# A change to a kernel

A Trainium2 kernel in Tile. Each change is traced through the code before it is run; then its result is given, and at the end why.

## The inputs

The reference program's inputs, by name, type and shape:

~~~text
x: float32 [4, 512, 512]
ctx_2048: float32 [4, 1024, 512]
mask_BxS2_bk0: bool [4, 1024]
g_xattn: float32 [2]
g_ffn: float32 [2]
L0_ffn_router_w: float32 [8, 512]
L0_ffn_wg: float32 [8, 512, 512]
L0_ffn_wu: float32 [8, 512, 512]
L0_ffn_wd: float32 [8, 512, 512]
L1_xattn_Wq: float32 [512, 512]
L1_xattn_bq: float32 [512]
L1_xattn_Wk: float32 [512, 512]
L1_xattn_bk: float32 [512]
L1_xattn_Wv: float32 [512, 512]
L1_xattn_bv: float32 [512]
L1_xattn_Wo: float32 [512, 512]
L1_xattn_bo: float32 [512]
L1_ffn_w1: float32 [8, 512, 2048]
L1_ffn_b1: float32 [8, 2048]
L1_ffn_w2: float32 [8, 2048, 512]
L1_ffn_b2: float32 [8, 512]
~~~

## The kernel

This version passes the check below. Parts that the changes do not touch are left out, as marked.

~~~python
from contextlib import ExitStack
import concourse.bass as bass
import concourse.tile as tile
from concourse import mybir
from concourse.masks import make_identity
from concourse._compat import with_exitstack
FP = mybir.dt.float32
BF = mybir.dt.bfloat16
F8 = mybir.dt.float8e4
U8 = mybir.dt.uint8
U32 = mybir.dt.uint32
AF = mybir.ActivationFunctionType
ALU = mybir.AluOpType
AX = mybir.AxisListType
PSUM = bass.MemoryType.PSUM
P = 128
# ... lines 17 to 47 left out
):
    nc = tc.nc
    B, S, D = x.shape
    M = mem.shape[1]
    E = wgT.shape[0]
    F = w1.shape[2]
    NT = S // P
    NK = D // P
    NM = M // P
    NF = F // P
    NH = 16
    HD = D // NH
    CAP = S // E
    HALF = 512
    def pool(stack, name, bufs=1, side=None, space=None):
        kw = {"name": name, "bufs": bufs}
        if side is not None:
            kw["side"] = side
        if space is not None:
            kw["space"] = space
        return stack.enter_context(tc.tile_pool(**kw))
# ... lines 69 to 72 left out
    ident_bf = const.tile([P, P], BF, tag="ident_bf", name="ident_bf")
# ... lines 74 to 79 left out
    for e in range(E):
        nc.gpsimd.memset(iota_e[:, e : e + 1], float(e))
    xs = []
    for b in range(B):
# ... lines 84 to 107 left out
    def ln_part(b, j, tag):
        if j == 0:
            mv_of[b] = stat.tile([P, NT, 2], FP, tag="mv", name=f"mv_{tag}_{b}", bufs=6)
        bn = stat.tile([P, 6], FP, tag="bn", name=f"bn_{tag}_{b}_{j}")
# ... lines 112 to 136 left out
    def ln_stats(b, tag, eng):
        mv = mv_of.pop(b)
        return mv[:, :, 0], rsqrt(mv[:, :, 1], NT, f"{tag}_{b}", eng)
# ... lines 140 to 149 left out
    NQ = B * NT
# ... lines 151 to 160 left out
    oh_all = sortp.tile([P, NQ, E], BF, tag="oh_all", name="oh_all")
# ... lines 162 to 166 left out
    earlier = sortp.tile([P, P], BF, tag="earlier", name="earlier")
# ... lines 168 to 172 left out
    ones_b = sortp.tile([P, P], BF, tag="ones_b", name="ones_b")
    nc.gpsimd.memset(ones_b, 1.0)
    room_e = sortp.tile([P, E], FP, tag="room_e", name="room_e")
    for e in range(E):
        nc.gpsimd.memset(room_e[:, e : e + 1], float(e * ROOM))
# ... lines 178 to 199 left out
    def place_of(n):
        return (n // NT + 1) % B, n % NT
    back_of = {}
    def fetch_row(back, b, j):
        t = ((b - 1) % B) * NT + j
# ... lines 205 to 209 left out
    def add_row(b, j, eng):
        xt = xs[b][:, j, :]
        eng.tensor_tensor(xt, xt, back_of.pop((b, j)), ALU.add)
# ... lines 213 to 221 left out
    memc = pool(late_stack, "memc")
# ... lines 223 to 226 left out
    def ln_tile(n, tag):
        b, j = place_of(n)
        bn = sst.tile([P, 6], FP, tag="bn", name=f"bn_{tag}_{n}")
        nc.vector.bn_stats(bn, xs[b][:, j, :])
        mv = sst.tile([P, 2], FP, tag="mv1", name=f"mv_{tag}_{n}")
        nc.vector.bn_aggr(mv, bn)
        ve = sst.tile([P, 1], FP, tag="ve1", name=f"ve_{tag}_{n}")
        nc.vector.tensor_scalar(ve, mv[:, 1:2], LN_EPS, None, ALU.add)
        lv = sst.tile([P, 1], FP, tag="lv1", name=f"lv_{tag}_{n}")
        nc.scalar.activation(lv, mv[:, 1:2], AF.Ln, bias=eps_t)
        r0 = sst.tile([P, 1], FP, tag="r01", name=f"r0_{tag}_{n}")
        nc.scalar.activation(r0, lv, AF.Exp, scale=-0.5)
        q0 = sst.tile([P, 1], FP, tag="q01", name=f"q0_{tag}_{n}")
        nc.vector.tensor_scalar(q0, r0, r0, ve, ALU.mult, ALU.mult)
        q1 = sst.tile([P, 1], FP, tag="q11", name=f"q1_{tag}_{n}")
        nc.vector.tensor_scalar(q1, q0, -0.5, 1.5, ALU.mult, ALU.add)
        rstd = sst.tile([P, 1], FP, tag=f"rs1{tag}", name=f"rstd_{tag}_{n}", bufs=4)
        nc.vector.tensor_scalar(rstd, q1, r0, None, ALU.mult)
        return mv, rstd
    def normalise_tile(dst, n, mv, rstd):
        b, j = place_of(n)
# ... lines 248 to 250 left out
    with ExitStack() as st:
        rawp = pool(st, "raw")
        wk = pool(st, "a_work", bufs=2)
        ps_s = pool(st, "a_ps_s", bufs=1, space=PSUM)
        ps_p = pool(st, "a_ps_p", bufs=2, space=PSUM)
        ps_1 = pool(st, "a_ps_1", bufs=1, space=PSUM)
        st.enter_context(
            tc.manual_schedule(engines={ET.PE, ET.Activation, ET.DVE, ET.Pool, ET.SP})
        )
        scale0 = 1.0 / float(D) ** 0.5
        mem_of, raw_of, asum_of, xn_of, xnT_of, pr_of, prT_of, s_of = (
# ... lines 262 to 265 left out
        def load_x(p):
            b = place_of(p * NT)[0]
            nc.sync.dma_start(out=xs[b], in_=x[b].rearrange("(t p) d -> p t d", p=P))
        def load_memT(p):
            b = place_of(p * NT)[0]
# ... lines 271 to 277 left out
        def load_first():
            b = place_of(0)[0]
# ... lines 280 to 284 left out
            t = memp.tile([P, NK, M], FP, tag="memT", name=f"memT_{b}", bufs=1)
            m = memp.tile([P, NM, D], FP, tag="mem", name=f"mem_{b}")
            nc.sync.dma_start(out=xs[b][:, 0, :], in_=x_0[:, 0, :])
            for h in range(M // HALF):
                for k in range(0, NK, 2):
                    nc.sync.dma_start(
                        out=t[:, k : k + 2, bass.ts(h, HALF)],
                        in_=memT_0[:, k : k + 2, bass.ts(h, HALF)],
# ... lines 293 to 300 left out
        def load_mem(p):
            b = place_of(p * NT)[0]
# ... lines 303 to 315 left out
        def set_valid(p):
# ... lines 317 to 320 left out
            else:
                junk = rawp.tile([P, NK * D], BF, tag="junk", name=f"junk_mk_{p}", bufs=1)
# ... lines 323 to 339 left out
        def weight_sum(q):
            asum = sst.tile([P, 1], FP, tag="asum", name=f"asum_{q}")
            junk = rawp.tile([P, NK * D], BF, tag="junk", name=f"junk_{q}", bufs=1)
            nc.scalar.activation(junk, raw_of[q], AF.Abs, accum_out=asum)
            asum_of[q] = asum
        def weight_scale(q):
            e, k = divmod(q, 3)
            tot = ps_1.tile([P, 512], FP, tag="tot", name=f"tot_{q}")
            nc.tensor.matmul(
                tot[:, 0:1], lhsT=ones, rhs=asum_of.pop(q), start=True, stop=True
# ... lines 350 to 359 left out
        def weight_store(q):
            e, k = divmod(q, 3)
            t = rawp.tile([P, NK * D], F8, tag="tern", name=f"t_{q}", bufs=3)
            nc.scalar.activation(t, raw_of.pop(q), AF.Copy, bias=-MAGIC, saturate=False)
# ... lines 364 to 371 left out
        def turn_x(n):
            xn = xn_of.pop(n)
            tp = ps_1.tile([P, NK, P], FP, tag="tpx", name=f"a_tp_{n}")
            for k in range(NK):
                nc.tensor.transpose(tp[:, k, :], xn[:, bass.ts(k, P)], ident)
            xnT = wk.tile([P, NK, P], FP, tag="xnT", name=f"a_xnT_{n}")
            nc.scalar.copy(xnT, tp)
            xnT_of[n] = xnT
        def scores(n):
            xnT, memT_t = xnT_of.pop(n), mem_of[n // NT][0]
            s_ps = ps_s.tile([P, M], FP, tag="s", name=f"a_s_{n}")
            for h in range(M // HALF):
                for k in range(NK):
                    nc.tensor.matmul(
                        s_ps[:, bass.ts(h, HALF)], lhsT=xnT[:, k, :],
                        rhs=memT_t[:, k, bass.ts(h, HALF)],
                        start=(k == 0), stop=(k == NK - 1),
                    )
            s_of[n] = s_ps
        def softmax(n):
# ... lines 392 to 394 left out
            nc.vector.tensor_tensor_reduce(
                out=pr, in0=s_of.pop(n), in1=bias, scale=scale0, scalar=-3.0e38,
# ... lines 397 to 403 left out
        def turn_p(n):
            pr = pr_of[n][0]
            prT = wk.tile([P, NM, P], FP, tag="prT", name=f"a_prT_{n}")
            for h in range(NM // 4):
                tp = ps_p.tile([P, 4, P], FP, tag="tp", name=f"a_tp2_{n}_{h}")
                for c in range(4):
                    nc.tensor.transpose(tp[:, c, :], pr[:, bass.ts(h * 4 + c, P)], ident)
                nc.scalar.copy(prT[:, bass.ts(h, 4), :], tp)
            prT_of[n] = prT
        def readout(n, between=None):
            prT, mem_t = prT_of.pop(n), mem_of[n // NT][1]
            o_ps = ps_1.tile([P, D], FP, tag="o", name=f"a_o_{n}")
            for c in range(NM):
# ... lines 417 to 420 left out
                if between is not None:
                    between(c)
            return o_ps
        def finish(n, o_ps):
            b, j = place_of(n)
            rr = sst.tile([P, 1], FP, tag="rr", name=f"a_rr_{n}")
            nc.vector.reciprocal(rr, pr_of.pop(n)[1])
# ... lines 428 to 432 left out
        def early_keys(ps, h, ks=range(NK)):
            for k in ks:
                nc.tensor.matmul(
                    ps[:, bass.ts(h, HALF)], lhsT=proj["k"][:, k, 0:P],
                    rhs=mem_of[B - 1][0][:, k, bass.ts(h, HALF)],
# ... lines 438 to 447 left out
        def route_2(n):
            xn, am = route_of[n]
            tp = ps_1.tile([P, NK, P], FP, tag="tpx", name=f"b_tp_{n}")
            for k in range(NK):
                nc.tensor.transpose(tp[:, k, :], xn[:, bass.ts(k, P)], ident)
            xnT = wk.tile([P, NK, P], FP, tag="bxnT", name=f"b_xnT_{n}", bufs=1)
            nc.scalar.copy(xnT, tp)
# ... lines 455 to 462 left out
            nc.vector.tensor_scalar(
                row[:, 0 : 2 * D].bitcast(BF), xn, -MAGIC, 127.0, ALU.add, ALU.min
# ... lines 465 to 488 left out
        def route_4(n):
# ... lines 490 to 504 left out
            else:
                total = sst.tile([P, E], BF, tag="oh_sum", name=f"b_ohsum_{n}")
# ... lines 507 to 520 left out
            row = route_of.pop(n)[1]
# ... lines 522 to 537 left out
        def warm(n, count):
            tot = ps_1.tile([P, 512], FP, tag="tot", name=f"tot_pe_{n}")
            for i in range(count):
                nc.tensor.matmul(
                    tot, lhsT=idle[:, 0:P], rhs=idle, start=(i == 0), stop=(i == count - 1)
                )
        idle = rawp.tile([P, 512], BF, tag="idle", name="idle_pe", bufs=1)
# ... lines 545 to 607 left out
        k0_ps = ps_s.tile([P, M], FP, tag="s", name="c_k_0")
# ... lines 609 to 616 left out
        v_all = memp.tile([P, NM, D], FP, tag="memT", name="c_v", bufs=1)
        acc_all = memp.tile([P, 4, 2, S], FP, tag="mem", name="c_acc")
        nc.scalar.activation(kT_all[:, 0, :], k0_ps, AF.Identity, bias=bk_t[:, 0:1])
    wk_t, wv_t, wq_t, wo_t = (proj[k] for k in "kvqo")
    memT_of = {0: mem_of[B - 1][0]}
    with ExitStack() as st:
        wk = pool(st, "b_work", bufs=2)
        wt_p = pool(st, "b_wt", bufs=3)
        ps_1 = pool(st, "b_ps_1", bufs=1, space=PSUM)
        ps_g = pool(st, "b_ps_g", bufs=2, space=PSUM)
        st.enter_context(
            tc.manual_schedule(engines={ET.PE, ET.Activation, ET.DVE, ET.Pool, ET.SP})
        )
        def small(shape, tag, dt=FP):
            return sortp.tile(shape, dt, tag=tag, name=f"b_{tag}")
        def per_tile(v):
            return v.unsqueeze(1).to_broadcast([P, NS, v.shape[-1]])
        def keys_0(o, n, ps, ks=range(NK)):
            for k in ks:
                nc.tensor.matmul(
                    ps, lhsT=wk_t[:, k, bass.ts(o, P)],
                    rhs=memT_of[0][:, k, bass.ts(n, HALF)],
                    start=(k == 0), stop=(k == NK - 1),
                )
            if k == NK - 1:
                nc.scalar.activation(
                    kT_all[:, o, bass.ts(n, HALF)], ps, AF.Identity, bias=bk_t[:, o : o + 1]
                )
        def values_0(c, ps, ks=range(NK)):
# ... lines 646 to 716 left out
        nc.vector.tensor_scalar(widx, expert, float(P), lane, ALU.mult, ALU.add)
# ... lines 718 to 738 left out
        def turn(src, tag, i, copy):
            tp = ps_1.tile([P, NK, P], BF, tag=f"t{tag[0]}", name=f"b_tp_{tag}_{i}")
            for k in range(NK):
                nc.tensor.transpose(tp[:, k, :], src[:, bass.ts(k, P)], ident_bf)
            dst = wk.tile([P, NK, P], BF, tag=tag, name=f"b_{tag}_{i}")
            copy(dst, tp)
            return dst
        def up(i):
            xT, w = xT_of.pop(i), wt_of[i]
            gu = []
            for m in range(2):
                ps = ps_g.tile([P, D], FP, tag=f"g{m}", name=f"b_g{m}_{i}")
# ... lines 751 to 768 left out
        def gate(i):
            r = h_of[i]
            h = wk.tile([P, D], FP, tag="h", name=f"b_h_{i}", bufs=3)
            nc.vector.tensor_tensor(h, gu_of.pop(i)[1], r, ALU.mult)
            hm = sst.tile([P, 1], FP, tag="hm", name=f"b_hm_{i}")
            nc.vector.tensor_reduce(hm, h, AX.X, ALU.max, apply_absolute_value=True)
            c1 = c_of.pop(i)
# ... lines 776 to 787 left out
        def whole_2(i):
            h, _ = h_of.pop(i)
            hi = wk.tile([P, D], BF, tag="hi", name=f"b_hi_{i}", bufs=3)
            nc.vector.tensor_scalar(hi, h, -MAGIC, 127.0, ALU.add, ALU.min)
            hi_of[i] = hi
        def down(i, hT, tag="y"):
# ... lines 794 to 796 left out
            w = wt_of.pop(i)
# ... lines 798 to 803 left out
        def store_y(i):
            y = wk.tile([P, D], FP, tag="y", name=f"b_ys_{i}", bufs=3)
            nc.scalar.activation(y, y_of.pop(i), AF.Copy, scale=cg_of.pop(i))
# ... lines 807 to 819 left out
            nc.vector.tensor_tensor(picked, ohs, per_tile(wsc[:, k]), ALU.mult)
            nc.vector.tensor_reduce(ws_all[:, k, :], picked, AX.X, ALU.add)
        mine = small([P, NQ, E], "mine")
        nc.vector.tensor_tensor(
            mine, oh_all, off.unsqueeze(1).to_broadcast([P, NQ, E]), ALU.mult
        )
        posf = small([P, NQ], "posf")
        nc.vector.tensor_reduce(posf, mine, AX.X, ALU.add)
        nc.vector.tensor_tensor(pos, posf, rank_all, ALU.add)
        terms_at = [0, 1, 2] + [i for i in range(4, NS) if i % 3]
        for i in range(-1, NS):
            if 3 <= i + 3 < NS:
                fetch(i + 3)
                fetch_w(i + 3)
            hT = None
            if 0 <= i - 3 < NS:
                hT = turn(hi_of.pop(i - 3), "hT", i - 3, nc.vector.tensor_copy)
            if 0 <= i - 4 < NS:
                store_y(i - 4)
            if 0 <= i - 2 < NS:
                whole_1(i - 2)
                whole_2(i - 2)
            if 0 <= i < NS:
                up(i)
                scales(i)
                square(i)
            if i + 1 < NS:
                row = row_of[i + 1][:, 0 : 2 * D].bitcast(BF)
                xT_of[i + 1] = turn(row, "xT", i + 1, nc.scalar.copy)
                if i == -1:
                    keys_0(1, 1, k_1b, range(2, NK))
            if i in terms_at:
                some_terms(terms_at.index(i))
            if hT is not None:
                down(i - 3, hT)
            if 0 <= i < NS:
                gate(i)
        i = NS - 1
        whole_1(i - 1)
        hT = turn(hi_of.pop(i - 2), "hT", i - 2, nc.scalar.copy)
        store_y(i - 3)
        k_2a = bank("g0", "k_2a")
        keys_0(2, 0, k_2a, range(0, 1))
        down(i - 2, hT)
        keys_0(2, 0, k_2a, range(1, 2))
        whole_1(i)
        whole_2(i - 1)
        whole_2(i)
        store_y(i - 2)
        hT = [
            turn(hi_of.pop(i - 1), "hT", i - 1, nc.vector.tensor_copy),
            turn(hi_of.pop(i), "xT", i, nc.vector.tensor_copy),
        ]
        down(i - 1, hT[0], "g1")
        down(i, hT[1], "g0")
        store_y(i - 1)
        store_y(i)
        keys_0(2, 0, k_2a, range(2, NK))
        keys_0(2, 1, bank("g1", "k_2b"))
        for j in range(NT):
            fetch_row(acc_all[:, j, 1, :], 0, j)
        def normal_0(j):
            mv, r0 = row_stats.pop(j)
            rstd = newton(mv[:, 1:2], r0, 1, f"c_{j}", nc.vector)
            nmr = stat.tile([P, 1], FP, tag="nmr1", name=f"nmr_r_{j}")
            nc.vector.tensor_scalar(nmr, mv[:, 0:1], rstd, -1.0, ALU.mult, ALU.mult)
            nc.scalar.activation(
                acc_all[:, j, 0, :], xs[0][:, j, :], AF.Identity, bias=nmr, scale=rstd
            )
        row_0(0)
        values_0(1, bank("y", "vp_1"))
        row_0(1)
        normal_0(0)
        values_0(2, bank("g0", "vp_2"))
        row_0(2)
        normal_0(1)
        row_0(3)
        normal_0(2)
        normal_0(3)
    sort_stack.close()
# ... lines 900 to 914 stand in the diff
        ET = mybir.EngineType
        st.enter_context(
            tc.manual_schedule(engines={ET.PE, ET.Activation, ET.DVE, ET.Pool})
        )
        NG = B * NK
        U = 16
        AHEAD = 21
        LAG = 4
        T0 = NG * U - AHEAD + 1
        R0 = T0 - 15
        ones_bf = big.tile([P, P], BF, tag="ones_bf", name="c_ones_bf")
        nc.gpsimd.memset(ones_bf, 1.0)
        pieces = []
        for i in range(2):
            t = big.tile([P, NT, 4, HD], BF, tag=f"pc{i}", name=f"c_pc_{i}")
            nc.gpsimd.memset(t, 0.0)
            pieces.append(t)
        kT_of = {g: kT_all[:, g % NK, :] for g in range(NG)}
        qT_of, oT_of = {}, {}
        mxn_of, mT_of, e_of, acc_of, ou_of, rec_of = {}, {}, {}, {}, {}, {}
        rstd_of, xn_of, xnT_of = {}, {}, {}
        o_bank = ps_o.tile([P, S], FP, tag="o", name="c_o")
        def load_memory(b):
            t = memc.tile([P, NK, M], FP, tag="memT", name=f"c_memT_{b}", bufs=1)
            nc.sync.dma_start(out=t, in_=memT[b].rearrange("(k p) m -> p k m", p=P))
            memT_of[b] = t
        def normal_act(tag, b, j):
            xn = wk.tile([P, D], FP, tag="xn", name=f"{tag}_xn_{b}_{j}")
            rstd, nmr = rstd_of[tag, b]
            nc.scalar.activation(
                xn, xs[b][:, j, :], AF.Identity, bias=nmr[:, j : j + 1],
                scale=rstd[:, j : j + 1],
            )
            return xn
        def row_scales(tag, b):
            mean, rstd = ln_stats(b, tag, nc.gpsimd)
            nmr = stat.tile([P, NT], FP, tag=f"nmr{tag}", name=f"nmr_{tag}_{b}", bufs=B - 1)
            nc.gpsimd.tensor_tensor(nmr, mean, rstd, ALU.mult)
            nc.gpsimd.tensor_scalar(nmr, nmr, -1.0, None, ALU.mult)
            rstd_of[tag, b] = rstd, nmr
        def normalise_q(b, j):
            if j == 0:
                xnT_of[b] = [
                    big.tile([P, 2, S], FP, tag="e", name=f"c_xnT_{b}_{i}", bufs=EB)
                    for i in range(2)
                ]
# ... lines 961 to 967 stand in the diff
                evacuate(i // by_act, xnT_of[b][i][:, :, bass.ts(j, P)], tp[:, 2 * i : 2 * i + 2, :])
# ... lines 969 to 975 stand in the diff
                        start=(k == 0), stop=(k == NK - 1),
                    )
                qT = big.tile([P, S], FP, tag="qT", name=f"c_qT_{b}_{o}", bufs=6)
                nc.vector.tensor_scalar(
                    qT, ps, bq_t[:, o : o + 1], scale1, ALU.add, ALU.mult
                )
                qT_of[b * NK + o] = qT
        open_of = {}
        def part(h):
            return range(NK) if h is None else range(2 * h, 2 * h + 2)
# ... lines 986 to 992 stand in the diff
                    ps, lhsT=wk_t[:, k, bass.ts(o, P)],
                    rhs=memT_of[b][:, k, bass.ts(n, HALF)],
                    start=(k == 0), stop=(k == NK - 1),
                )
            if h == 0:
                return
            del open_of["k", g, n]
            nc.scalar.activation(
                kT_of[g][:, bass.ts(n, HALF)], ps, AF.Identity, bias=bk_t[:, o : o + 1]
            )
# ... lines 1003 to 1009 stand in the diff
                nc.tensor.matmul(
                    ps, lhsT=memT_of[b][:, k, bass.ts(c, P)], rhs=wv_t[:, k, :],
                    start=(k == 0), stop=(k == NK - 1),
                )
            if h == 0:
                return
            del open_of["v", b, c]
# ... lines 1017 to 1023 stand in the diff
                        start=(o == 0), stop=(o == NK - 1),
                    )
                y = wk.tile([P, D], FP, tag="xn", name=f"c_y_{b}_{j}")
# ... lines 1027 to 1032 stand in the diff
            if t >= 0 and t < NG * U:
                g, k = divmod(t, U)
                c, p = divmod(k, 2)
                todo_t = (2 * p, 2 * p + 1) if t < T0 else range(4)
            u = t + AHEAD
            if u < NG * U:
                gs, ks = divmod(u, U)
                jn, ph = divmod(ks, 2)
                j, n = divmod(jn, 2)
                if ks == 0:
                    mxn_of[gs] = stat.tile(
# ... lines 1044 to 1063 stand in the diff
                    s_of[i], lhsT=qT_of[gs][r, bass.ts(j, P)],
                    rhs=kT_of[gs][r, bass.ts(n, HALF)], start=True, stop=True,
                )
            for i in todo_t:
                r = slice(i * HD, (i + 1) * HD)
                nc.tensor.matmul(
                    t_of[i], lhsT=kT_of[g][r, bass.ts(c, P)], rhs=qT_of[g][r, :],
                    start=False, stop=True,
                )
            for m, i in enumerate(todo_t):
                if m % 2 == 0:
                    e_of[t + m // 2] = e_t = big.tile(
                        [P, 2, S], FP, tag="e", name=f"c_e_{t + m // 2}", bufs=EB
                    )
                nc.scalar.activation(e_t[:, i % 2, :], t_of[i], AF.Exp)
            for i in todo_s:
# ... lines 1080 to 1085 stand in the diff
            nc.vector.tensor_reduce(mm, mxn, AX.X, ALU.max)
            nm = stat.tile([P, NT, 4], FP, tag="cnm", name=f"c_nm_{g}")
            nc.gpsimd.tensor_scalar(nm, mm, -1.0, None, ALU.mult)
            for i in range(3):
                nc.gpsimd.tensor_copy(pc[:, :, :, i], nm)
# ... lines 1091 to 1097 stand in the diff
                )
            mT = wk.tile([P, S], BF, tag="mT", name=f"c_mT_{g}")
            nc.scalar.copy(mT, tp.rearrange("p j q -> p (j q)"))
            mT_of[g] = mT
        def weigh(g, c, h):
            b, o = divmod(g, NK)
            hs = bass.ts(h, S // 2)
            for i in range(4):
                nc.tensor.matmul(
                    o_bank[i * HD : (i + 1) * HD, hs],
                    lhsT=v_all[:, c, bass.ts(o * 4 + i, HD)],
                    rhs=e_of[g * U + 2 * c + i // 2][:, i % 2, hs],
                    start=(c == 0 and h == 0), stop=(c == NM - 1 and h == 1),
                )
            if c == NM - 1 and h == 1:
                ou_of[g] = wk.tile([P, S], FP, tag="ou", name=f"c_ou_{g}", bufs=1)
                nc.scalar.copy(ou_of[g], o_bank)
        one_chain = [g for g in range(2, NG - 2) if g not in (3, 7, 11)]
        chains = []
        def add_chunks(t):
            g, k = divmod(t, U)
            c, p = divmod(k, 2)
            if c == 0 or (g == NG - 1 and c >= NM - 2):
                return
            if c == 4 and (g not in one_chain or p == 0):
                return
            eng = nc.vector if t >= T0 else nc.gpsimd
            h = 1 if g in one_chain else c // 4
            if c == 1 or c == 5 and g not in one_chain:
                turn = chains.count(p) % 2
                chains.append(p)
                acc = acc_all[:, 2 * turn + p]
                acc_of[g, h, p] = acc
                eng.tensor_tensor(acc, e_of[t - 2], e_of[t], ALU.add)
            else:
# ... lines 1133 to 1139 stand in the diff
                    (e_of[g * U + 2 * c], e_of[g * U + 2 * c + 1]) for c in (NM - 2, NM - 1)
                ]
            for n, term in enumerate(terms):
                for i in range(4):
                    nc.tensor.matmul(
                        ps[i * HD : (i + 1) * HD, :], lhsT=ones[:, 0:HD],
                        rhs=term[i // 2][:, i % 2, :],
                        start=(n == 0), stop=(n == len(terms) - 1),
                    )
            if h == 1 and g == NG - 1:
                return ps
            if h == 0 or g in one_chain:
                rec_of[g] = wk.tile([P, S], FP, tag="rec", name=f"c_rec_{g}", bufs=1)
                nc.scalar.copy(rec_of[g], ps)
            else:
                nc.vector.tensor_tensor(rec_of[g], rec_of[g], ps, ALU.add)
        def divide(g, q):
            rq = rec_of[g][:, bass.ts(q, P)]
            nc.vector.reciprocal(rq, rq)
            if q == NT - 1:
                oT = big.tile([P, S], FP, tag="oT", name=f"c_oT_{g}", bufs=5)
                eng = nc.vector if g == NG - 2 else nc.gpsimd
                eng.tensor_tensor(oT, ou_of.pop(g), rec_of[g], ALU.mult)
                oT_of[g] = oT
        out_of, tp_of = {}, {}
        def reuse_memory():
            t = memc.tile([P, 2, NK, D], FP, tag="memT", name="c_wo_d_w", bufs=1)
            nc.sync.dma_start(out=t[:, 0], in_=WoT.rearrange("(k p) o -> p k o", p=P))
            nc.sync.dma_start(
                out=t[:, 1], in_=w1[0, :, 0:D].rearrange("(k p) f -> p k f", p=P)
            )
            xt = w3p.tile([P, NK, B, S], FP, tag="w3", name="d_xnT")
            return t[:, 0], t[:, 1], xt
        def normal_d(b, j, mean, rstd):
            xn = wk.tile([P, D], FP, tag="xn", name=f"d_xn_{b}_{j}")
            nc.vector.tensor_scalar(
                xn, xs[b][:, j, :], mean, rstd, ALU.subtract, ALU.mult
# ... lines 1177 to 1183 stand in the diff
                return tp
            leave_d(tp, b, j, eng)
        def leave_d(tp, b, j, eng):
            dst = d_xnT[:, :, b, bass.ts(j, P)]
            if eng is nc.scalar:
                nc.scalar.copy(dst, tp)
            else:
                nc.vector.tensor_copy(dst, tp)
        def ln_last(j):
            bn = stat.tile([P, 6], FP, tag="bn", name=f"bn_e_{j}")
            nc.vector.bn_stats(bn, xs[B - 1][:, j, :])
            mv = stat.tile([P, 2], FP, tag="mv1", name=f"mv_e_{j}", bufs=4)
# ... lines 1196 to 1202 stand in the diff
                    start=(o == 0), stop=False,
                )
            out_of[j] = ps
        def out_end(j):
            nc.tensor.matmul(
                out_of[j], lhsT=oT_of[NG - 1][:, bass.ts(j, P)], rhs=wo_last[:, NK - 1, :],
                start=False, stop=True,
            )
            xt = xs[B - 1][:, j, :]
            nc.vector.scalar_tensor_tensor(
                xt, out_of.pop(j), gate_x1, xt, ALU.mult, ALU.add
            )
        def divide_last(j, ps):
            q = bass.ts(j, P)
            g = NG - 1
            if j == 0:
                oT_of[g] = big.tile([P, S], FP, tag="oT", name=f"c_oT_{g}", bufs=5)
            rq = rec_of[g][:, q]
            nc.vector.tensor_tensor(rq, rq, ps[:, q], ALU.add)
            nc.vector.reciprocal(rq, rq)
            nc.vector.tensor_tensor(oT_of[g][:, q], ou_of[g][:, q], rq, ALU.mult)
        LEAD = AHEAD + 2
        early = {}
        for i, (f, args) in enumerate(
            [(project_v, (0, c)) for c in (6, 7)] + [(project_k, (3, n)) for n in range(2)]
        ):
            for h in range(2):
                if (i, h) != (0, 0):
                    early[4 * i + 2 * h - AHEAD + 1] = (f, args, h)
        stats_at = {89: ("c", 2), 121: ("d", 0), 153: ("c", 3), 185: ("d", 1), 217: ("d", 2)}
        xnT_of[0] = [
            big.tile([P, 2, S], FP, tag="e", name=f"c_xnT_0_{i}", bufs=EB) for i in range(2)
        ]
        for j in range(NT):
            xn_of[0, j] = acc_all[:, j, 0, :]
            turn_q(0, j, 2 if j < NT - 1 else 1)
# ... lines 1239 to 1244 stand in the diff
                    b = d // (NK * U)
                    normalise_q(b, j)
                d = t + LEAD + NT - j
                if d % (NK * U) == 0 and 1 <= d // (NK * U) < B:
                    turn_q(d // (NK * U), j)
            if (t + LEAD) % U == 0 and 0 <= t + LEAD < NG * U:
                g = (t + LEAD) // U
                if g >= NK:
                    for q in range(NT):
                        divide((t - 24) // U, q)
                    if t // U in one_chain:
                        acc = acc_of[t // U, 1, 0]
                        nc.vector.tensor_tensor(acc, acc, e_of[t - 1], ALU.add)
                if t in stats_at:
                    tag, b = stats_at[t]
                    for j in range(NT):
                        ln_part(b, j, tag)
                if g % NK == 0:
                    project_q(g // NK)
                if g >= NK:
                    project_k(g, 0)
                    project_k(g, 1)
            d = t - R0
            if 2 <= d < 14:
                leave_d(
                    tp_of.pop(d - 2), *divmod(d - 2, NT), (nc.vector, nc.scalar)[d % 2]
                )
            if 0 <= d < 12:
                b, j = divmod(d, NT)
                xn_of[b, j] = normal_act("d", b, j)
            if t >= -AHEAD and (t < T0 or t % 2 == 0):
                score_pairs(t)
            if t - 1 in stats_at:
                tag, b = stats_at[t - 1]
                row_scales(tag, b)
            if t in early:
                f, args, h = early[t]
                f(*args, h)
            for b, w, d in [(1, 4, t + LEAD)] + [(b, 8, t + 84 - b * NK * U) for b in (2, 3)]:
                if 0 <= d < 4 * w and d % w == 0:
                    back = (
                        acc_all[:, d // w, 0, :] if b == 1 else
                        wk.tile([P, D], FP, tag="xn", name=f"b_back_{b}_{d}")
                    )
                    fetch_row(back, b, d // w)
                if 0 <= d < 4 * w and d % w == w // 2 + 1:
                    add_row(b, d // w, nc.gpsimd)
                if b == 1 and w < d < 5 * w and d % w == 1:
                    ln_part(b, d // w - 1, "c")
                if b == 1 and d == 4 * w + 3:
                    row_scales("c", b)
            if (t + 6) % U == 0 and 0 <= (t + 6) // U < NG:
                split_maxima((t + 6) // U)
            if 0 <= t < NG * U:
                add_chunks(t)
            if (t + 2) % U == 0 and 0 <= (t + 2) // U < NG:
                turn_maxima((t + 2) // U)
            if 0 <= t - LAG < NG * U:
                g, k = divmod(t - LAG, U)
                if k == 0 and g % NK == 0 and g:
                    for c in range(NM):
                        project_v(g // NK, c)
                if t < T0:
                    weigh(g, k // 2, k % 2)
                elif t % 2 == 0:
                    weigh(g, k // 2, 0)
                    weigh(g, k // 2, 1)
            d = t - R0 - 1
            if 0 <= d < 12:
                b, j = divmod(d, NT)
                tp_of[d] = turn_d(ps_s, "s", b, j, xn_of.pop((b, j)), None)
            d = t - 2 * LAG
            if 0 <= d < NG * U - 1 and (d % U == 15 or d % U == 7 and d // U not in one_chain):
                sum_chunks(d // U, d % U // 8)
            if (t + LEAD) % (NK * U) == (NK - 1) * U and 0 <= t:
                b = (t + LEAD) // (NK * U) + 1
                if b < B:
                    load_memory(b)
            d = t - 24
            if d >= 0 and d % U < NT and d // U in (0, NG - 3, NG - 2):
                divide(d // U, d % U)
            d = t - 29
            if 0 <= d < (NG - 1) * U and d % (NK * U) == (NK - 1) * U:
                project_out(d // (NK * U))
            if t == NG * U - 38:
                wo_last, w1_first, d_xnT = reuse_memory()
            if t == NG * U - 49:
                nc.vector.tensor_scalar(bo_t, bo_t, gate_x1, None, ALU.mult)
            d = t - (NG * U - 48)
            if 0 <= d < 4 * NT and d % 4 == 0:
                xt = xs[B - 1][:, d // 4, :]
                nc.gpsimd.tensor_tensor(xt, xt, bo_t, ALU.add)
        out_begin(0)
        ps = sum_chunks(NG - 1, 1)
# ... lines 1339 to 1342 left out
        xn = normal_d(B - 1, 0, *ln_last(0))
# ... lines 1344 to 1348 left out
        turn_d(ps_s, "s", B - 1, 0, xn, nc.scalar)
# ... lines 1350 to 1352 left out
    with ExitStack() as st:
        wp = pool(st, "d_w", bufs=8)
        wk = pool(st, "d_work", bufs=2)
        ps_t = pool(st, "d_ps_t", bufs=2, space=PSUM)
        ps_h = pool(st, "d_ps_h", bufs=3, space=PSUM)
        ps_o = pool(st, "d_ps_o", bufs=2, space=PSUM)
# ... lines 1359 to 1361 left out
        for j in range(1, NT):
            xn = normal_d(B - 1, j, *ln_last(j))
            turn_d(ps_t, "tp", B - 1, j, xn, (nc.vector, nc.scalar)[j % 2])
        for e in range(E):
            w1c, w2c = [], []
            for n in range(NW):
# ... lines 1368 to 1370 left out
                t = wp.tile([P, NK, FW], FP, tag="w", name=f"d_w1_{e}_{n}")
# ... lines 1372 to 1375 left out
            for n in range(NW):
                t = wp.tile([P, NF // NW, D], FP, tag="w", name=f"d_w2_{e}_{n}")
# ... lines 1378 to 1383 left out
            hT = wk.tile([P, NF, B * CAP], FP, tag="hT", name=f"d_hT_{e}")
            for f in range(NF):
                ps = ps_h.tile([P, 512], FP, tag="h", name=f"d_h_{e}_{f}")
                n, fo = divmod(f, NF // NW)
                for k in range(NK):
                    nc.tensor.matmul(
                        ps[:, 0 : B * CAP],
# ... lines 1391 to 1394 left out
                nc.scalar.activation(
                    hT[:, f, :], ps[:, 0 : B * CAP], AF.Gelu, bias=b1_t[:, e, f : f + 1]
# ... lines 1397 to 1399 left out
            rows = slice(r0, r0 + CAP)
            for half in range(B * CAP // P):
                last = e == E - 1 and half == B * CAP // P - 1
                for o in ((slice(0, D // 2), slice(D // 2, D)) if last else (slice(0, D),)):
                    ps = ps_o.tile([P, D], FP, tag="o", name=f"d_o_{e}_{half}_{o.start}")
# ... lines 1405 to 1412 left out
                    elif half == 0:
                        nc.vector.tensor_scalar(b2_t, b2_t, gate_f1, None, ALU.mult)
                        for b in range(B):
# ... lines 1416 to 1428 left out
def kernel(**inputs):
# ... lines 1430 to 1432 left out
    a = {k: np.asarray(v) for k, v in inputs.items()}
    E, _, F = a["L1_ffn_w1"].shape
# ... lines 1435 to 1458 left out
    arrays = {f"in_{k}": np.ascontiguousarray(v) for k, v in arrays.items()}
    nc = bacc.Bacc("TRN2", target_bir_lowering=False, num_devices=1)
    args = [
        nc.dram_tensor(k, v.shape, mybir.dt.from_np(v.dtype), kind="ExternalInput").ap()
        for k, v in arrays.items()
    ]
    args.append(nc.dram_tensor("out_0", a["x"].shape, FP, kind="ExternalOutput").ap())
# ... lines 1466 to 1469 left out
~~~

## The check

Each version is built for the chip and then run in the instruction-level simulator with its race detector on. The run must end, and the outputs must be finite and agree with the reference within bounds. A version can fail by a data race, a semaphore race, a deadlock, NaN or inf, wrong values, a read of memory that it has not written, or a refusal by the build. The simulator fills memory that was never written with NaN and refuses most reads of bytes that still belong to an earlier tile. Tile gives a tile its slot at its first write; tiles of one tag take their slots in the order in which the code first writes them, while other ready work may be reordered; a deadlock over slots is found when the kernel is built. The race detector takes semaphore waits and drains, with what follows from them, as order. Queue order serves between TensorE's matmuls and transposes, except in the row-tile case below; on another engine it does not order a compute instruction's write after an earlier compute instruction's read, whatever the distance. It also counts as data races, when nothing orders them, two engines on one PSUM bank and 32-partition quadrant, reads included; two matmuls from different row tiles of one tiling mode into one bank and quadrant; and two Pool instructions in which different Q7 cores both read or both write the same 16 partitions, the cores being counted from each operand's start partition. A wait on an engine's compute instruction covers its earlier compute instructions. Most reads of SBUF or PSUM bytes last written under another tensor's name are refused, padding included.

## Change 1, to the kernel above

~~~diff
--- before.py
+++ after.py
@@ -900,15 +900,20 @@
     with ExitStack() as st:
         big = pool(st, "c_big")
         wk = pool(st, "c_work", bufs=2)
-        class Ring:
+        class Places:
             def __init__(self, pool_, count):
-                self.pool_, self.count, self.given = pool_, count, 0
-            def tile(self, shape, dtype, tag, name):
+                self.pool_, self.until, self.now, self.given = pool_, [-1e3] * count, -1e3, 0
+                self.place_of = {}
+            def tile(self, shape, dtype, name, until=1.2):
                 self.given += 1
-                return self.pool_.tile(
-                    shape, dtype, tag=f"{tag}{self.given % self.count}", name=name, bufs=1
-                )
-        ps_s = ps_t = Ring(pool(st, "c_ps_r", bufs=1, space=PSUM), 7)
+                k = min(range(len(self.until)), key=lambda k: self.until[k])
+                self.until[k] = self.now + until + 1e-4 * self.given
+                tile_ = self.pool_.tile(shape, dtype, tag=f"s{k}", name=name, bufs=1)
+                self.place_of[name] = k
+                return tile_
+            def expect(self, name, until):
+                self.until[self.place_of[name]] = self.now + until
+        ps_s = Places(pool(st, "c_ps_r", bufs=1, space=PSUM), 7)
         ps_o = pool(st, "c_ps_o", bufs=1, space=PSUM)
         scale1 = 1.0 / float(HD) ** 0.5
         EB = 9
@@ -961,7 +966,7 @@
             xn_of[b, j] = normal_act("c", b, j)
         def turn_q(b, j, by_act=1):
             xn = xn_of.pop((b, j))
-            tp = ps_s.tile([P, 4, P], FP, tag="s", name=f"c_tpx_{b}_{j}")
+            tp = ps_s.tile([P, 4, P], FP, name=f"c_tpx_{b}_{j}")
             for k in range(NK):
                 nc.tensor.transpose(tp[:, k, :], xn[:, bass.ts(k, P)], ident)
             for i in range(2):
@@ -969,7 +974,7 @@
         def project_q(b):
             xnT = xnT_of.pop(b)
             for o in range(NK):
-                ps = ps_s.tile([P, 512], FP, tag="s", name=f"c_q_{b}_{o}")
+                ps = ps_s.tile([P, 512], FP, name=f"c_q_{b}_{o}")
                 for k in range(NK):
                     nc.tensor.matmul(
                         ps, lhsT=wq_t[:, k, bass.ts(o, P)], rhs=xnT[k // 2][:, k % 2, :],
@@ -986,7 +991,9 @@
         def project_k(g, n, h=None):
             b, o = divmod(g, NK)
             if h != 1:
-                open_of["k", g, n] = ps_s.tile([P, 512], FP, tag="s", name=f"c_k_{g}_{n}")
+                open_of["k", g, n] = ps_s.tile(
+                    [P, 512], FP, name=f"c_k_{g}_{n}", until=1.2 if h is None else 3.5
+                )
             ps = open_of["k", g, n]
             for k in part(h):
                 nc.tensor.matmul(
@@ -1003,7 +1010,7 @@
         def project_v(b, c, h=None, ps=None):
             if h != 1:
                 open_of["v", b, c] = ps or ps_s.tile(
-                    [P, 512], FP, tag="s", name=f"c_vp_{b}_{c}"
+                    [P, 512], FP, name=f"c_vp_{b}_{c}", until=1.2 if h is None else 3.5
                 )
             ps = open_of["v", b, c]
             for k in part(h):
@@ -1017,7 +1024,7 @@
             nc.scalar.copy(v_all[:, c, :], ps)
         def project_out(b):
             for j in range(NT):
-                ps = ps_s.tile([P, 512], FP, tag="s", name=f"c_out_{b}_{j}")
+                ps = ps_s.tile([P, 512], FP, name=f"c_out_{b}_{j}")
                 for o in range(NK):
                     nc.tensor.matmul(
                         ps, lhsT=oT_of[b * NK + o][:, bass.ts(j, P)], rhs=wo_t[:, o, :],
@@ -1027,6 +1034,21 @@
                 nc.vector.tensor_tensor(y, ps, bo_t, ALU.add)
                 nc.vector.scalar_tensor_tensor(
                     xs[b][:, j, :], y, gate_x1, xs[b][:, j, :], ALU.mult, ALU.add
+                )
+        begun_of = {}
+        def begin_t(t, heads, ahead):
+            return {
+                i: ps_s.tile(
+                    [P, S], FP, name=f"c_t_{t}_{i}", until=50.0 if ahead else 1.05 + 0.31 * m
+                )
+                for m, i in enumerate(heads)
+            }
+        def add_maxima(t, t_of, qs, start):
+            for i, tile_ in t_of.items():
+                r = slice(i * HD, i * HD + 3)
+                nc.tensor.matmul(
+                    tile_[:, qs], lhsT=ones_bf[r, :], rhs=mT_of[t // U][r, qs],
+                    start=start, stop=False,
                 )
         def score_pairs(t):
             todo_t = todo_s = ()
@@ -1044,20 +1066,19 @@
                         [P, NT, 4, 2], FP, tag="cmxn", name=f"c_mxn_{gs}"
                     )
                 todo_s = (2 * ph, 2 * ph + 1)
-            s_of, t_of = {}, {}
-            for kind, i in (
-                [("s", i) for i in todo_s[:1]] + [("t", i) for i in todo_t]
-                + [("s", i) for i in todo_s[1:]]
-            ):
-                if kind == "s":
-                    s_of[i] = ps_s.tile([P, HALF], FP, tag="s", name=f"c_s_{u}_{i}")
-                else:
-                    t_of[i] = ps_t.tile([P, S], FP, tag="s", name=f"c_t_{t}_{i}")
-            for i in todo_t:
-                r = slice(i * HD, i * HD + 3)
-                nc.tensor.matmul(
-                    t_of[i], lhsT=ones_bf[r, :], rhs=mT_of[g][r, :], start=True, stop=False
-                )
+            s_of = {}
+            begun = t in begun_of
+            t_of = begun_of.pop(t, {})
+            for n_, i in enumerate(todo_s):
+                s_of[i] = ps_s.tile(
+                    [P, HALF], FP, name=f"c_s_{u}_{i}", until=(0.97, 1.34)[n_]
+                )
+            if not begun:
+                t_of = begin_t(t, todo_t, False)
+            for m, i in enumerate(t_of):
+                ps_s.expect(f"c_t_{t}_{i}", 1.05 + 0.31 * m)
+            if todo_t:
+                add_maxima(t, t_of, slice(S // 2 if begun else 0, S), not begun)
             for i in todo_s:
                 r = slice(i * HD, (i + 1) * HD)
                 nc.tensor.matmul(
@@ -1080,6 +1101,10 @@
                 nc.vector.tensor_reduce(
                     mxn_of[gs][:, j, i, n : n + 1], s_of[i], AX.X, ALU.max
                 )
+            if 0 <= t < R0 - 1 and (t + 1) % U:
+                heads = [i for i in range(4) if i not in todo_t]
+                begun_of[t + 1] = begin_t(t + 1, heads, True)
+                add_maxima(t + 1, begun_of[t + 1], slice(0, S // 2), True)
         def split_maxima(g):
             mxn, pc = mxn_of.pop(g), pieces[g % 2]
             mm = stat.tile([P, NT, 4], FP, tag="cmm", name=f"c_mm_{g}")
@@ -1091,7 +1116,7 @@
                 if i < 2:
                     nc.gpsimd.tensor_tensor(nm, nm, pc[:, :, :, i], ALU.subtract)
         def turn_maxima(g):
-            tp = ps_s.tile([P, NT, P], BF, tag="s", name=f"c_mtp_{g}")
+            tp = ps_s.tile([P, NT, P], BF, name=f"c_mtp_{g}")
             for j in range(NT):
                 nc.tensor.transpose(
                     tp[:, j, :], pieces[g % 2][:, j].rearrange("p i d -> p (i d)"), ident_bf
@@ -1133,7 +1158,9 @@
                 acc = acc_of[g, h, p]
                 eng.tensor_tensor(acc, acc, e_of[t], ALU.add)
         def sum_chunks(g, h):
-            ps = ps_s.tile([P, S], FP, tag="s", name=f"c_sum_{g}_{h}")
+            ps = ps_s.tile(
+                [P, S], FP, name=f"c_sum_{g}_{h}", until=20.0 if g == NG - 1 and h == 1 else 1.3
+            )
             terms = [(acc_of[g, h, 0], acc_of[g, h, 1])]
             if g == NG - 1 and h == 1:
                 terms += [
@@ -1177,7 +1204,10 @@
             )
             return xn
         def turn_d(pool_, tag, b, j, xn, eng):
-            tp = pool_.tile([P, NK, P], FP, tag=tag, name=f"d_tp_{b}_{j}")
+            if pool_ is ps_s:
+                tp = ps_s.tile([P, NK, P], FP, name=f"d_tp_{b}_{j}", until=1.6)
+            else:
+                tp = pool_.tile([P, NK, P], FP, tag=tag, name=f"d_tp_{b}_{j}")
             for k in range(NK):
                 nc.tensor.transpose(tp[:, k, :], xn[:, bass.ts(k, P)], ident)
             if eng is None:
@@ -1196,7 +1226,7 @@
             nc.vector.bn_aggr(mv, bn)
             return mv[:, 0:1], rsqrt(mv[:, 1:2], 1, f"e_{j}", nc.vector)
         def out_begin(j):
-            ps = ps_s.tile([P, 512], FP, tag="s", name=f"c_out_{B - 1}_{j}")
+            ps = ps_s.tile([P, 512], FP, name=f"c_out_{B - 1}_{j}", until=20.0)
             for o in range(NK - 1):
                 nc.tensor.matmul(
                     ps, lhsT=oT_of[NG - NK + o][:, bass.ts(j, P)], rhs=wo_last[:, o, :],
@@ -1239,6 +1269,7 @@
             if j == 1:
                 project_v(0, 6, 0, o_bank)
         for t in range(-LEAD, NG * U + LAG):
+            ps_s.now = float(t)
             for j in range(NT):
                 d = t + LEAD + NT + 1 - j
                 if d % (NK * U) == 0 and 1 <= d // (NK * U) < B:
~~~

### Trace

1. The diff by hunk. The printed constants give B=4, NT=NK=4, NM=8, S=D=512, HD=32, NG·U=256, T0=236, R0=221.
- `Ring` becomes `Places`: seven tags s0..s6, bufs=1, in `c_ps_r`. Each tile takes the tag with the smallest `until`; `ps_t` goes.
- `turn_q`, `project_q`, `project_out`, `turn_maxima`: `tag=` dropped, `until` 1.2.
- `project_k`, `project_v`: `until` 3.5 for tiles opened in halves.
- New `begun_of`, `begin_t`, `add_maxima`: the maxima matmul into `c_t_*` can be split at column 256.
- `score_pairs`: s tiles (0.97, 1.34), then t tiles, then `expect`.
- End of `score_pairs`: the tiles of t+1 are opened (`until` 50) and columns 0:256 written.
- `sum_chunks` 1.3 (20 for the last), `turn_d` 1.6, `out_begin` 20.
- `ps_s.now = float(t)` each trip.

2. Space and calls. Every tile is at most 512 fp32, one bank. Seven tags plus `o_bank` make 8 banks, as before. All printed `ps_s.tile` calls on `Places` lose `tag=`, and `turn_d` branches on `pool_ is ps_s`. The phase-d `ps_t` is its own plain pool. For t<0 and t≥256, `todo_t` is empty, so `begin_t` returns `{}` and `expect` is not called.

3. Do the tiles opened ahead match the heads of t+1? At t=0, `todo_t`=(0,1), `heads`=[2,3], and t=1 has p=1, heads (2,3). At t=1, `heads`=[0,1], and t=2 has p=0. At t=15, `(t + 1) % U` is 0, so nothing is opened and t=16 runs whole with `start=True`. The last opening is t=219 for 220, below T0, so the four-head trips are never begun. Each begun tile is popped on the next trip.

4. Who writes `mT_of[(t+1)//U]` before the moved read? `(t + 1) % U` is nonzero, so the group is that of t. `turn_maxima(g)` wrote it at t=16g−2. Rows `i*HD : i*HD+3` are the same as before; only the columns are sliced. The operands stay bf16 in SBUF with an fp32 PSUM output.

5. Does the split accumulate correctly? The Trainium skill, "PSUM — Partial Sum Buffer", states that a first matmul clears the written-bits of the whole bank on the quadrants it writes, and that a later one overwrites where the bit is clear and adds where it is set.
- The first half has `start=True` and 128 output partitions. It clears the bank and sets columns 0:256.
- The second half, `slice(S // 2, S)` with `start=False`, finds clear bits and overwrites, so stale bytes are not added.
- The `kT_of[g]` matmul then adds over 0:512.
- The same page warns that a second first-matmul in the bank would clear the open group. That needs another tile on the tag in between, tested in step 7.

6. Row tiles. All three writes of `c_t_{t}_{i}` use SBUF rows from `i*HD`, one row tile, so TensorE queue order serves. A following tile of another head on that bank waits for the release, which follows the `Exp` or the reduce that waited on the matmuls.

7. Can a tile take a tag whose holder still has accesses to come? The `1e-4 * self.given` term stays near 0.13 at most.
- Begun tiles: now+50 against at most now+3.5, never the minimum. `expect` lowers them only after the s tiles are placed, and the next allocation follows their `Exp` lines.
- Early halves: opened at t=−16, −12, −8 and closed two trips later. For t=−16, `until` is −12.5, while s tiles reach −14+1.34=−12.66. `project_v(0, 6, 0, o_bank)` takes no place.
- `turn_d` tiles: placed at t−1 with t+0.6 and read by `leave_d` at t before `score_pairs`. In between only `sum_chunks` (t=223, 231, among these trips) allocates, and it finds lower entries. The last `project_k` pair is at t=217.
- `project_v` at t=68 puts 8 tiles through 5 free tags, each read by `nc.scalar.copy` before the next tile is made.

8. Unbegun trips hold the dangerous order: `add_maxima` writes a t tile before the s matmuls. A t tile sharing a tag with an s tile would make the s matmul wait for an `Exp` that needs a later matmul.
- t=16k: nothing is allocated earlier in the trip (`project_q`/`project_k` need t%16=9, `turn_q` t%64=37..40). Old entries are at most about t+0.36+0.13, under t+0.97, so four distinct tags are picked from seven.
- t=221..235: old entries are at most t+0.6+0.13; again distinct.
- t≥236, even: the previous four end at (t−2)+1.98+0.13, below t+1.05.
No such sharing arises.

9. Begun trips with earlier allocations, five free tags. At t=37, one `turn_q` tile, then s0 and s1 among four old tags. At t=57 (g=5), two key tiles leave three old tags. At t=41 (g=4; likewise 105 and 169):
- `c_q_1_0..3` and `c_k_4_0` fill all five at 42.2; `c_k_4_1` reuses the first.
- `c_s_62_0` takes the next and sets it to 41.97.
- That is now the minimum, so `c_s_62_1` gets the same tag.

10. Does that shared tag close a cycle? The matmul into `c_s_62_1` waits for the release of `c_s_62_0`, that is for `nc.vector.tensor_reduce(mxn_of[gs][:, j, i, n : n + 1], s_of[i], ...)` with i=0. That reduce needs the first s matmul, ahead on TensorE, and `mxn_of[3]`, placed at ks=0. The VectorE instructions ahead of it on this trip (`divide`, the `one_chain` add of `e_of[t - 1]`, the `qT` evacuations) were all written before the first s matmul. Between the second s matmul and the reduce the code writes only t matmuls and ScalarE `Exp`. So VectorE reaches the reduce without anything behind the stalled matmul. The first writes also come in code order, 0 then 1. The result is a stall, and the release orders the two row tiles on the bank. How `manual_schedule` resolves such a wait is left open here.

11. Tail, now=259. `out_begin` and the last sum hold 279; at most four plus one, leaving two tags near 256 for `turn_d`. Lines 1339 to 1352 are partly left out.

12. Weighing. Heads, `mT` reads and written-bits agree, and no tag is taken from a tile that a later TensorE instruction must still write. The riskiest place is the tag shared by `c_s_62_0` and `c_s_62_1`, closed by the reduce depending only on earlier work. Next is the `start=False` half, closed by `add_maxima(t + 1, begun_of[t + 1], slice(0, S // 2), True)`. A slot deadlock at build is the possible fault, not a certain one. The forecast is a pass.

Verdict before the run: it passes the check (chance of passing: 68 in 100).

### Result

The version passed the check. It also gave the right result on a Trainium2 chip.

## Why change 1 passed

A near version deadlocked:

~~~text
DeadlockException: Deadlock detected!
Tile c_memT_2_7093 (needed by I-7094, InstDMACopy from kernel.py::944) is waiting for a slot of tag 'memT' of pool 'memc' (bufs=1); all of that tag's slots are held by c_memT_1_5329.
Tile c_s_62_0_5778 (needed by I-5782, InstMatmult from kernel.py::1084) is waiting for a slot of tag 's2' of pool 'c_ps_r' (bufs=1); all of that tag's slots are held by c_t_41_2_5723.
If the tiles on a line above must be live at the same time, raise bufs= for their tag or give some of them another tag.
  line 1497, in kernel: with tile.TileContext(nc) as tc:
~~~

From that version to this one:

~~~diff
--- before.py
+++ after.py
@@ -1070,6 +1070,4 @@
             begun = t in begun_of
             t_of = begun_of.pop(t, {})
-            for m, i in enumerate(t_of):
-                ps_s.expect(f"c_t_{t}_{i}", 1.05 + 0.31 * m)
             for n_, i in enumerate(todo_s):
                 s_of[i] = ps_s.tile(
@@ -1078,4 +1076,6 @@
             if not begun:
                 t_of = begin_t(t, todo_t, False)
+            for m, i in enumerate(t_of):
+                ps_s.expect(f"c_t_{t}_{i}", 1.05 + 0.31 * m)
             if todo_t:
                 add_maxima(t, t_of, slice(S // 2 if begun else 0, S), not begun)
~~~

The weak point is `expect` in `score_pairs`. It lowers a begun tile's `until` from 50 while its second `add_maxima` half, its `kT_of[g]` matmul and its `Exp` are still to come.

At t=41, four `project_q` tiles and two `project_k` tiles set all five free tags to about 42.22 (41+1.2 plus roughly 0.02). In the near version `expect` ran first and put `c_t_41_2` at 41+1.05=42.05, the minimum, so `c_s_62_0` took its tag `s2`. The message names this pair.

The deciding rule comes from the code and the message. A `bufs=1` tag frees only after its holder's last read, here the `Exp`. That read needs the `kT_of[g]` matmul, which is written after the s matmul waiting for the slot. `manual_schedule` lists `ET.PE`, so TensorE's instructions keep the written order here, and the cycle closes. The `c_memT_2` line is likely a consequence, since readers of `c_memT_1` sit behind the stall. The build gave no program.

Here `ps_s.expect(...)` follows the s allocations, so begun tags still hold about 90. `c_s_62_0` takes a projection tag at 41.99 and `c_s_62_1` shares it. That only stalls, because the releasing `tensor_reduce` needs just the earlier s matmul.

The trace in hindsight. Step 7 decided it: "`expect` lowers them only after the s tiles are placed". Step 9 counted t=41 correctly.

Step 7 holds one false item, "`sum_chunks` (t=223, 231". At t=223, d=215 gives group 13, which is in `one_chain`, so nothing is allocated; only t=231 allocates.

Step 11 rested on left-out lines, and step 10 left the behaviour of `manual_schedule` open. The successful build settles both slot doubts, including the tag shared by `c_s_62_0` and `c_s_62_1`. The right result on the chip supports step 5's `start=False` half. Step 12 ranked the shared s tag as riskiest, while the near version broke on the position of `expect`.

To carry over. When PSUM tags are chosen by an estimated release time, check every line that lowers an estimate against the allocations written before the holder's last access. Do the sum on the trip where the most tiles were placed just before.
